# A change to a kernel

A Trainium2 kernel in raw Bass. Each change is traced through the code before it is run; then its result is given, and at the end why.

## The inputs

The reference program's inputs, by name, type and shape:

~~~text
x: float32 [12500, 48]
src: int32 [200000]
dst: int32 [200000]
edge_attr_32: float32 [200000, 32]
edge_attr_48: float32 [200000, 48]
L0_gnn_W1: float32 [128, 128]
L0_gnn_b1: float32 [128]
L0_gnn_W2: float32 [128, 48]
L0_gnn_b2: float32 [48]
L1_gnn_eps: float32 [1]
~~~

## The kernel

This version passes the check below. Parts that the changes do not touch are left out, as marked.

~~~python
import math
from contextlib import ExitStack
import concourse.bass as bass
from concourse import mybir
F32 = mybir.dt.float32
F32R = mybir.dt.float32r
I32 = mybir.dt.int32
U32 = mybir.dt.uint32
ALU = mybir.AluOpType
ACT = mybir.ActivationFunctionType
AX = mybir.AxisListType
N = 12500
D = 48
DE = 32
H = 128
E = 200000
P = 128
TILES = 4
GE = P * TILES
UNROLL = 4
WIN = 48
GROUPS = -(-E // GE)
ITERS = -(-GROUPS // UNROLL)
LAST = GROUPS - 1 - (ITERS - 1) * UNROLL
SLOTS = ITERS * UNROLL
EPAD = SLOTS * GE
HALVES = SLOTS // 2
CHUNKS = 10
CN = N // CHUNKS
CB = 10
NP = CN // CB
PAIRS = SLOTS // 2
PARTS = 2
RING = 8
TALL = P // 2
HB = CB // 2
PIECES = 2 * CHUNKS
EARLY = CHUNKS - 1
NORM_ITER = ITERS - 1 - 2 * EARLY
ACCW = P * ITERS
XROWS = N + 1
TROWS = -(-(XROWS + P) // P) * P
NORM_EPS = 1e-5
PLACED = 3
BANKS = 4
SPLIT_X = 8
FIRST_PICK, LAST_PICK = SPLIT_X + PIECES // 2 + 1, 2 * (ITERS - 4)
SPLIT_X1 = LAST_PICK + 2
LAST_HALVES = ((EARLY - 1, 1), (EARLY, 1))
ROUND = 1.5 * 2 ** 23
FIRST = 4
LISTED, SPLITS = 4, 4
SRC_AT = PIECES * HB * D - SLOTS * TILES
def plan(rates, last_group):
    picks, units, done, begun = [], {}, 0, None
    for s, rate in rates:
        units[s] = []
        for n in range(math.ceil(done), math.ceil(done + rate)):
            at, end = s + (n - done) / rate, s + (n + 1 - done) / rate
            if n % CHUNKS == 0:
                begun = at
            units[s].append((n // CHUNKS, n % CHUNKS))
            if n % CHUNKS == CHUNKS - 1:
                select = math.ceil(end - 0.38)
                picks.append((select + 1, math.floor(begun - 1.9), select))
        done += rate
    kept = [p for p in picks if p[0] <= last_group]
    return kept, {s: [(q, c) for q, c in u if q < len(kept)] for s, u in units.items()}
def plan_pairs(first, last):
    picks, units = [], {}
    for s in range(first, last - 2, 4):
        for begin, end in ((s, s), (s + 1, s + 1), (s + 2, s + 3)):
            q, each = len(picks), CHUNKS // (end - begin + 1)
            for step in range(begin, end + 1):
                units[step] = [(q, (step - begin) * each + c) for c in range(each)]
            picks.append((2 * (end + 2) + 1, begin - 1, end + 1))
    return picks, units
AHEAD = 2
PLAN0, PRODUCTS0 = plan_pairs(FIRST_PICK, LAST_PICK)
PICK0_OF = {group: q for q, (group, _, _) in enumerate(PLAN0)}
PLAN, PRODUCTS = plan([(s, 10 if s < 0 else 8 if s < UNROLL * NORM_ITER else 7) for s in range(-AHEAD, GROUPS)], GROUPS - 1)
PICK_OF = {group: q for q, (group, _, _) in enumerate(PLAN)}
assert len(PICK_OF) == len(PLAN) and UNROLL * LISTED <= SLOTS and SLOTS % SPLITS == 0
assert CHUNKS * NP * CB == N and NP <= P and ACCW >= N and ITERS <= P and CB * D <= GE and WIN + D + DE == P
assert TROWS // P * D <= ACCW and UNROLL * GE <= SRC_AT
assert all(HB * D * (i - NORM_ITER + 1) <= SRC_AT + UNROLL * TILES * i for i in range(NORM_ITER, ITERS))
def build(nc, x, xT, src_tiles, dst_tiles, dst_groups, e32, e48, w1, w2, b1, b2, eps, ident, iota, center, normed,
          src_rows, src_columns, places, earlier, spare, out):
    ctx = ExitStack()
    with ctx:
        def sb(name, shape, dt=F32):
            return ctx.enter_context(nc.sbuf_tensor(name, shape, dt))
        def pb(name, shape, dt=F32):
            return ctx.enter_context(nc.psum_tensor(name, shape, dt))
        def sem(name):
            return ctx.enter_context(nc.semaphore(name))
        def sems(name, n):
            return [sem(f"{name}{k}") for k in range(n)]
        rows_dram = nc.dram_tensor("rows_dram", (SLOTS, P), F32, kind="Internal").ap()
        x1_dram = nc.dram_tensor("x1_dram", (N, D), F32, kind="Internal").ap()
        table = [nc.dram_tensor(f"table{n}_dram", (TROWS, D), F32, kind="Internal").ap() for n in range(2)]
        ident_sb = sb("ident_sb", [P, P])
        iota_sb = sb("iota_sb", [P, WIN])
        center_sb = sb("center_sb", [TALL + D, D])
        w1_dst = sb("w1_dst", [D, H])
        w2_sb = sb("w2_sb", [H, D])
        b1_sb = sb("b1_sb", [H, 1])
        b2_sb = sb("b2_sb", [P, D])
        res_scale = sb("res_scale", [P, 1])
        norm_eps = sb("norm_eps", [P, 1])
        root_eps = sb("root_eps", [P, 1])
        zeros = sb("zeros", [D, 1])
        ones = sb("ones", [ITERS, P])
        low = sb("low", [ITERS, UNROLL])
        high = sb("high", [ITERS, UNROLL])
        base = sb("base", [ITERS, UNROLL])
        wide = sb("wide", [ITERS, UNROLL])
        normed_sb = sb("normed_sb", [ITERS, 1])
        late = sb("late", [ITERS, UNROLL])
        base_row = sb("base_row", [1, SLOTS], I32)
        n_wide = sb("n_wide", [1, 1])
        n_wide_i = sb("n_wide_i", [1, 1], I32)
        rel = sb("rel", [P, SLOTS, TILES])
        dst_t = rel[:, :, :].rearrange("p g t -> p (g t)").bitcast(I32)
        idx = sb("idx", [P, 2, TILES], U32)
        edge = sb("edge", [P, RING, TILES, P])
        e48_sb = sb("e48_sb", [P, UNROLL, TILES, D])
        x_win = sb("x_win", [D, UNROLL, TALL])
        w_edge = sb("w_edge", [P, UNROLL, H])
        edgeT = sb("edgeT", [P, UNROLL, GE])
        hT = sb("hT", [H, 2, GE])
        pre1 = sb("pre1", [P, UNROLL, TILES, D])
        msg = sb("msg", [P, UNROLL, TILES, D])
        places_sb = sb("places_sb", [NP, CHUNKS])
        at_place = sb("at_place", [NP, PLACED, CHUNKS, P], F32R)
        place_row = sb("place_row", [NP, PLACED, P])
        col_place = sb("col_place", [P, SLOTS])
        spread = col_place[0:ITERS, :].rearrange("p (q c) -> p q c", c=UNROLL)
        col_rest = sb("col_rest", [P, SLOTS])
        picked = sb("picked", [P, D, CB])
        x1_parts = sb("x1_parts", [NP, CHUNKS, PARTS, CB * D], F32R)
        acc = sb("acc", [P, ACCW])
        zero_table = acc[:, 0:TROWS // P * D]
        staged = acc[TALL:TALL + D, 0:CN]
        feats = sb("feats", [NP, PIECES, HB * D])
        resid_sb = sb("resid_sb", [P, PIECES * HB * D])
        resid = resid_sb[0:NP, :].rearrange("p (c n) -> p c n", c=PIECES)
        dst_g = resid_sb[0:ITERS, 0:UNROLL * GE].bitcast(I32)
        rows_sb = resid_sb[0:SLOTS // SPLITS, 0:SPLITS * P]
        src_all = resid_sb[:, SRC_AT:SRC_AT + SLOTS * TILES].bitcast(U32)
        square = sb("square", [NP, 2, HB * D])
        mean = sb("mean", [NP, PIECES, HB])
        var = sb("var", [NP, PIECES, HB])
        std = sb("std", [NP, PIECES, HB])
        rstd = sb("rstd", [NP, PIECES, HB])
        dst_idx = sb("dst_idx", [P, TILES], U32)
        dst_f = sb("dst_f", [P, TILES])
        w_full = sb("w_full", [P, H])
        earlier_sb = sb("earlier_sb", [P, P])
        spare_sb = sb("spare_sb", [P, 1])
        same = picked[:, :, :].rearrange("p f k -> p (f k)")[:, 0:P]
        same_earlier = picked[:, :, :].rearrange("p f k -> p (f k)")[:, P:2 * P]
        n_earlier = sb("n_earlier", [P, 1])
        to_spare = sb("to_spare", [P, 1])
        target = sb("target", [P, 1], U32)
        addend = sb("addend", [P, D])
        ps_t = [pb(f"ps_t{k}", [P, GE]) for k in range(2)]
        ps_h = [pb(f"ps_h{k}", [H, GE]) for k in range(2)]
        ps_as = pb("ps_as", [P, H + WIN])
        ps_a = [ps_as[0:WIN, 0:H], ps_as[TALL:TALL + WIN, 0:H]]
        ps_s = [ps_as[0:D, H:H + WIN], ps_as[TALL:TALL + D, H:H + WIN]]
        ps_out = pb("ps_out", [P, 2 * TILES * D + CHUNKS])
        ps_m = ps_out[:, 0:2 * TILES * D].rearrange("p (g t f) -> p g t f", g=2, t=TILES)
        ps_iota = ps_out[:, 0:WIN]
        ps_places = ps_out[0:NP, 2 * TILES * D:]
        ps_nodes = pb("ps_nodes", [P, GE])
        ps_early = pb("ps_early", [P, CB * D])[:, :]
        ps_picked = [ps[:, 0:CB * D] for ps in (*ps_h, *ps_t)]
        ps_rows = ps_nodes[0:SLOTS // SPLITS, 0:SPLITS * P]
        ps_row, ps_merged = ps_t[1][:, 0:P], ps_h[1][:, 0:D]
        s_dst_g = sem("s_dst_g")
        s_dst_t = sem("s_dst_t")
        s_ident = sem("s_ident")
        s_normed = sem("s_normed")
        s_const = sem("s_const")
        s_set = sem("s_set")
        s_table = sem("s_table")
        s_spread = sem("s_spread")
        s_wide = sem("s_wide")
        s_windows = sem("s_windows")
        s_n_wide = sem("s_n_wide")
        s_known = sem("s_known")
        s_prologue = sem("s_prologue")
        s_general = sem("s_general")
        s_passed = sem("s_passed")
        s_xT = sem("s_xT")
        s_x = sem("s_x")
        s_x1 = sem("s_x1")
        s_out = sem("s_out")
        s_iota = sem("s_iota")
        s_first_src = sem("s_first_src")
        s_src = sem("s_src")
        s_listed = sem("s_listed")
        s_rows_x = sem("s_rows_x")
        s_turned = sem("s_turned")
        s_rows = sem("s_rows")
        s_rows_dram = sem("s_rows_dram")
        s_rel = sem("s_rel")
        s_dst_again = sem("s_dst_again")
        N_CONST = 16
        def layer_sems(n):
            per_slot = {"edges": RING // 2, "window": UNROLL, "rows": RING, "row": PLACED}
            counts = ("onehot", "awin", "stat", "trans", "edgeT", "pre", "h", "msgp", "sum", "msg", "seg", "acc",
                      "parts", "zeroed", "places", "ten", "picked", "staged", "nodes",
                      "resid", "square", "var", "std", "rstd", "norm")
            return {**{w: sems(f"s{n}_{w}", k) for w, k in per_slot.items()}, **{w: sem(f"s{n}_{w}") for w in counts}}
        def general_sems(n):
            counts = ("zeroed", "table", "idx", "edges", "dst", "rows", "trans", "edgeT", "pre", "h", "msgp", "sum",
                      "msg", "row", "same", "merged", "addend", "added", "step")
            return {w: sem(f"g{n}_{w}") for w in counts}
        S0, S1 = layer_sems(0), layer_sems(1)
        G0, G1 = general_sems(0), general_sems(1)
        block = ctx.enter_context(nc.Block())
        def wait_group(eng, s, i, u, back=0):
            if UNROLL * i + u - back < 0:
                return
            eng.wait_ge(s, i * UNROLL + (u - back + 1))
        def wait_count(eng, s, h, per, n):
            if isinstance(h, int) and per * h + n <= 0:
                return
            eng.wait_ge(s, h * per + n)
        def peeled(eng, body, count):
            body(0)
            with eng.Fori(1, count) as i:
                body(i)
        def chunk_of(i):
            late = i - NORM_ITER
            return divmod(late, 2) if 0 <= late < 2 * EARLY else None
        def layer(body, tail):
            for g in range(GROUPS + tail):
                i, u = divmod(g, UNROLL)
                body(i, u, chunk_of(i), chunk_of(i - 1))
        def layer_by_pairs(body):
            for p in range(HALVES + 3):
                body(p)
        def pair(p):
            return [g for g in (2 * p, 2 * p + 1) if p >= 0 and g < GROUPS]
        def wait_for(eng, s, g):
            if g >= 0:
                eng.wait_ge(s, g + 1)
        def piece_at(p, back):
            if p - back == 2 * ITERS - 5:
                return EARLY - 1, 1
            late = (p - back) // 2 - NORM_ITER
            return divmod(late, 2) if (p - back) % 2 == 0 and 0 <= late < 2 * EARLY - 1 else None
        def is_group(i, u):
            return 0 <= i * UNROLL + u < GROUPS
        def number(piece, after=0):
            return piece[0] * 2 + (piece[1] + after)
        def gathered(S, g):
            return TILES - 1 if g in (PICK_OF if S is S1 else PICK0_OF) else TILES
        def landed(S, g):
            return 16 * sum(gathered(S, k) for k in range(g % RING, g + 1, RING))
        def turns(q):
            return q // PLACED + 1
        def groups_of(i):
            return range(LAST + 1 if last_iteration(i) else UNROLL)
        def first_iteration(i):
            return isinstance(i, int) and i == 0
        def last_iteration(i):
            return isinstance(i, int) and i == ITERS - 1
        def first_nodes(eng, held, name, i):
            fresh = [eng.alloc_register(f"{name}{i}_{u}") for u in range(UNROLL)]
            eng.load(fresh, base_row[0:1, i * UNROLL:(i + 1) * UNROLL])
            values = [eng.snap(r, donate=True).with_bounds(min_val=0, max_val=N - WIN) for r in fresh]
            for r in held:
                eng.free_register(r)
            held[:] = fresh
            return values
        def by_width(eng, general, windowed):
            eng.wait_ge(s_known, 2)
            wide_groups = eng.value_load(n_wide_i[0:1, 0:1], min_val=0, max_val=SLOTS)
            with eng.If(wide_groups > 0):
                general()
            with eng.Else():
                windowed()
        def one(t, piece):
            return t[:, bass.ds(number(piece), 1)]
        def nodes_in_psum(piece):
            bank = ps_early if piece in LAST_HALVES else ps_nodes
            return bank[0:NP, 0:HB * D].unsqueeze(1)
        def chunks_of(nodes):
            return nodes.rearrange("p (c h) n -> p c (h n)", h=2)
        def by_chunk(sums):
            return sums[0:D, 0:N].rearrange("d (c n) -> d c n", c=CHUNKS)
        def by_node(dram):
            return dram.rearrange("(c p k) f -> p c (k f)", c=CHUNKS, p=NP)
        def store_chunk(sp, n, c):
            S, dram, nodes, done = ((S0, x1_dram, feats, s_x1), (S1, out, resid, s_out))[n]
            sp.wait_ge(S["norm"], number((c, 1), 1))
            sp.dma_start(by_node(dram)[:, bass.ds(c, 1)], chunks_of(nodes)[:, bass.ds(c, 1)]).then_inc(done, 16)
        @block.sync
        def _(sp):
            def load_e32(done, half, slot):
                sp.dma_start(edge[:, slot:slot + 2, :, 2 * D:P].rearrange("p g t f -> p (g t) f"),
                             e32[bass.ds(half, 1), :, :].rearrange("a p (t f) -> (a p) t f", f=DE)).then_inc(done, 16)
            def load_e48(done, half, slot):
                sp.dma_start(e48_sb[:, slot:slot + 2, :, :].rearrange("p g t f -> p (g t f)"),
                             e48[bass.ds(half, 1), :, :].rearrange("a p n -> (a p) n")).then_inc(done, 16)
            first = FIRST * UNROLL * TILES
            sp.dma_start(src_all[:, 0:first], src_tiles[:, 0:first]).then_inc(s_first_src, 16)
            sp.dma_start(dst_g, dst_groups).then_inc(s_dst_g, 16)
            sp.dma_start(dst_t, dst_tiles).then_inc(s_dst_t, 16)
            held = []
            def load_row(S, q, group):
                if q >= PLACED:
                    sp.wait_ge(S["places"], q - PLACED + 1)
                sp.dma_start(place_row[:, q % PLACED, :], rows_dram[group:group + 1, :].to_broadcast([NP, P])).then_inc(S["row"][q % PLACED], 16)
            def load_rows(steps):
                for q, (group, find, _) in enumerate(PLAN):
                    if find in steps:
                        load_row(S1, q, group)
            starts = []
            def loads0(p):
                i = p // 2
                if p % 2 == 0:
                    starts[:] = first_nodes(sp, held, "first", i)
                if p == 2 * LISTED + 6:
                    sp.wait_ge(s_rows, 1)
# ... lines 330 to 340 left out
                if p in (4, 6):
                    for k in range(CHUNKS // 2 * (p // 2 - 2), CHUNKS // 2 * (p // 2 - 1)):
                        sp.dma_start(chunks_of(feats)[:, k:k + 1], by_node(x[0:N, :])[:, k:k + 1]).then_inc(s_rows_x, 16)
                stored = i - NORM_ITER - 6
                if p % 2 == 1 and stored >= 0 and stored % 2 == 0:
                    store_chunk(sp, 0, stored // 2)
            def loads1(i, c):
                for h in range(2):
                    wait_group(sp, S1["sum"], i, 2 * h + 1, back=UNROLL)
                    load_e48(S1["edges"][h], i * 2 + h, 2 * h)
                    if not first_iteration(i):
                        load_rows(range(i * UNROLL + 2 * h - 2, i * UNROLL + 2 * h))
                if first_iteration(i):
                    for k in range((ITERS - 1 - NORM_ITER - 6) // 2 + 1, CHUNKS):
                        store_chunk(sp, 0, k)
                    load_rows(range(-1, 2))
                if c is not None:
                    store_chunk(sp, 1, c)
            def loads_and_stores():
                for i in range(1, ITERS):
                    stored = i - NORM_ITER - 3
                    loads1(i, stored // 2 if stored >= 0 and stored % 2 == 0 else None)
            def windowed():
                loads0(0)
                loads0(1)
                sp.wait_ge(S0["window"][UNROLL - 1], 16)
                for c in range(CHUNKS):
                    sp.dma_start(by_chunk(acc)[:, bass.ds(c, 1), :], by_chunk(xT)[:, bass.ds(c, 1), :]).then_inc(s_xT, 16)
                first = FIRST * UNROLL * TILES
                sp.dma_start(src_all[:, first:], src_tiles[:, first:]).then_inc(s_src, 16)
                for p in range(2, HALVES):
                    loads0(p)
                sp.wait_ge(S0["places"], len(PLAN0))
                load_rows(range(-UNROLL, -1))
                loads1(0, None)
# ... lines 376 to 380 left out
            def general_layer(G, n):
                def loads(h):
                    wait_count(sp, G["added"], h, 32 * TILES, 0)
                    sp.dma_start(idx[:, 0:2, :].rearrange("p g t -> p (g t)"),
                                 src_tiles[:, bass.ds(h * 2 * TILES, 2 * TILES)]).then_inc(G["idx"], 16)
                    (load_e48 if n else load_e32)(G["edges"], h, 0)
                sp.wait_ge(G["zeroed"], 1)
                sp.dma_start(table[n].rearrange("(p r) f -> p (r f)", p=P), zero_table).then_inc(G["table"], 16)
                peeled(sp, loads, HALVES)
                sp.wait_ge(G["added"], 16 * TILES * SLOTS)
                sp.wait_ge(G["table"], 16)
                sp.dma_start(chunks_of(resid), by_node(table[n][0:N, :])).then_inc(G["table"], 16)
# ... lines 393 to 408 left out
        def _(pool):
            def gather(cols, rows_of, index, done):
                pool.indirect_dma_start(out=cols, out_offset=None, in_=rows_of,
                                        in_offset=bass.IndirectOffsetOnAxis(ap=index, axis=0)).then_inc(done, 16)
            def src_of(i, u, t):
                return src_all[:, (i * UNROLL + u) * TILES + t:(i * UNROLL + u) * TILES + t + 1]
            def gathers(S, rows_of, read, i):
                for u in groups_of(i):
                    g = i * UNROLL + u
                    wait_for(pool, S[read], g - RING)
                    pool.sem_inc(s_passed, 1)
                    for t in range(gathered(S, g)):
                        gather(edge[:, g % RING, t, D:2 * D], rows_of, src_of(i, u, t), S["rows"][g % RING])
            pool.wait_ge(s_first_src, 16)
            gathers(S0, x, "trans", 0)
            def windowed():
                def others(S, rows_of, read):
                    for i in range(1, ITERS):
                        if S is S0 and i == FIRST:
                            pool.wait_ge(s_src, 16)
                        gathers(S, rows_of, read, i)
                others(S0, x, "trans")
                pool.wait_ge(s_x1, 16 * CHUNKS)
                gathers(S1, x1_dram, "sum", 0)
                others(S1, x1_dram, "sum")
            def general_layer(G, n):
                def steps(h):
                    for u in range(2):
# ... lines 437 to 439 left out
                        for t in range(TILES):
                            gather(edge[:, u, t, D:2 * D], x1_dram if n else x, idx[:, u, t:t + 1], G["rows"])
                            if n == 0:
                                gather(edge[:, u, t, 0:D], x, dst_idx[:, t:t + 1], G["rows"])
# ... lines 444 to 451 left out
            def general():
                for u in range(UNROLL):
                    pool.wait_ge(S0["rows"][u], 16 * TILES)
                general_layer(G0, 0)
                pool.wait_ge(s_x1, 16 * CHUNKS)
                general_layer(G1, 1)
            by_width(pool, general, windowed)
        @block.scalar
        def _(act):
# ... lines 461 to 470 left out
            def squares(S, slot, centred):
                nc.scalar.activation(square[:, slot:slot + 1, :], centred, ACT.Square).then_inc(S["square"], 1)
            def deviations(S, c):
                act.wait_ge(S["var"], number(c, 1))
                nc.scalar.activation(one(std, c), one(var, c), ACT.Sqrt, bias=norm_eps[0:NP, :], scale=1.0 / D).then_inc(S["std"], 1)
            def squares_of_sums(n, S, c):
                act.wait_ge(S["resid" if n else "nodes"], number(c, 1))
                squares(S, c[1], one(resid, c) if n else nodes_in_psum(c))
            def stage(S, i, c):
                act.wait_ge(S["acc"], i * UNROLL)
                nc.scalar.activation(staged[:, :].unsqueeze(1), by_chunk(acc)[:, bass.ds(c, 1), :], ACT.Copy).then_inc(S["staged"], 1)
# ... lines 482 to 498 left out
            def steps1(i, u, c, before):
                if before is not None and u == 1:
                    squares_of_sums(1, S1, before)
                if is_group(i, u):
                    wait_group(act, S1["sum"], i, u)
                    nc.scalar.activation(msg[:, u, :, :], pre1[:, u, :, :], ACT.Relu).then_inc(S1["msg"], 1)
                if c is not None and c[1] == 0 and u == 2:
                    stage(S1, i, c[0])
                if before is not None and u == 2:
                    deviations(S1, before)
            def windowed():
                for n, S in ((0, S0), (1, S1)):
                    if n == 0:
                        layer_by_pairs(steps0)
                        act.wait_ge(S0["msg"], GROUPS)
                        nc.scalar.activation(ps_iota, iota_sb[:, :], ACT.Copy).then_inc(s_iota, 1)
                    else:
                        layer(steps1, 0)
                    for h in range(2):
                        squares_of_sums(n, S, (EARLY, h))
                    for h in range(2):
                        deviations(S, (EARLY, h))
            def norm(S):
                for m in range(PIECES + 1):
                    if m < PIECES:
                        if m >= 2:
                            act.wait_ge(S["var"], m - 1)
                        act.wait_ge(S["resid"], m + 1)
                        squares(S, m % 2, one(resid, divmod(m, 2)))
                    if m >= 1:
                        deviations(S, divmod(m - 1, 2))
            def general_steps0(h):
                for u in range(2):
                    wait_count(act, G0["trans"], h, 2, u + 1)
                    nc.scalar.activation(edgeT[:, 0, :], ps_t[0][:, :], ACT.Copy).then_inc(G0["edgeT"], 1)
                    wait_count(act, G0["pre"], h, 2, u + 1)
                    nc.scalar.activation(hT[:, 0, :], ps_h[0][:, :], ACT.Relu, bias=b1_sb[:, :]).then_inc(G0["h"], 1)
            def general_steps1(h):
                for u in range(2):
                    wait_count(act, G1["sum"], h, 2, u + 1)
                    nc.scalar.activation(msg[:, 0, :, :], pre1[:, 0, :, :], ACT.Relu).then_inc(G1["msg"], 1)
            def general():
                peeled(act, general_steps0, HALVES)
                norm(S0)
                peeled(act, general_steps1, HALVES)
                norm(S1)
# ... lines 545 to 549 left out
        def _(pe):
# ... lines 551 to 558 left out
            def sum_messages(S, g):
                if S is S1 and g % 2 == 0:
                    wait_for(pe, S["acc"], g - 1)
                wait_for(pe, S["msg"], g)
                for t in range(TILES):
                    last = nc.tensor.matmul(ps_s[g % 2], lhsT=msg[:, g % UNROLL, t, :], rhs=edge[:, g % RING, t, 0:WIN],
                                            start=(t == 0), stop=(t == TILES - 1))
                last.then_inc(S["seg"], 1)
            def output_layer(g):
                wait_for(pe, S0["h"], g)
                for t in range(TILES):
                    last = nc.tensor.matmul(ps_m[:, g % 2, t, :], lhsT=hT[:, g % 2, t * P:(t + 1) * P], rhs=w2_sb[:, :],
                                            start=True, stop=True)
                last.then_inc(S0["msgp"], 1)
            def turn_places():
                n = SLOTS // SPLITS
                pe.wait_ge(s_listed, 1)
                for k in range(SPLITS):
                    last = nc.tensor.transpose(ps_rows[:, k * P:(k + 1) * P], col_place[:, k * n:(k + 1) * n], ident_sb[:, :])
                last.then_inc(s_turned, 1)
            def transposes(g):
                pe.wait_ge(S0["rows"][g % RING], landed(S0, g))
                for t in range(TILES):
                    if t == 1:
                        pe.wait_ge(S0["window"][g % UNROLL], 16 * (g // UNROLL) + 16)
                    last = nc.tensor.transpose(ps_t[g % 2][:, t * P:(t + 1) * P], edge[:, g % RING, t, :], ident_sb[:, :])
                last.then_inc(S0["trans"], 1)
            def edges_there(p):
                pe.wait_ge(S0["edges"][p % (RING // 2)], 16 * (p // (RING // 2)) + 16)
            def steps0(p):
                if pair(p):
# ... lines 590 to 594 left out
                    for g in pair(p):
                        transposes(g)
                    wait_for(pe, *((S0["stat"], 2 * p - 1) if p < 4 else (S0["acc"], 2 * p - 7)))
                    first = 2 * p % UNROLL
                    nc.tensor.matmul(ps_as[:, 0:H], lhsT=x_win[:, first:first + 2, :].rearrange("d g n -> d (g n)"), rhs=w1_dst[:, :],
                                     start=True, stop=True).then_inc(S0["awin"], 1)
                else:
                    wait_for(pe, S0["acc"], 2 * p - 7)
                for g in pair(p - 3):
# ... lines 604 to 624 left out
                if c is not None:
                    pe.wait_ge(S0["staged"], c[0] + 1)
                    if c == (EARLY - 1, 1):
                        pe.wait_ge(S0["picked"], 2 * len(PLAN0))
                    elif c != (0, 0):
                        pe.wait_ge(S0["norm"], number(c))
                    to_nodes(S0, staged, c)
            def steps1(i, u, c, before):
                if u % 2 == 0:
                    for back in (2, 1):
                        if is_group(i, u - back):
                            sum_messages(S1, i * UNROLL + u - back)
                if before is not None and u == 0:
                    pe.wait_ge(S1["staged"], before[0] + 1)
                    to_nodes(S1, staged, before)
                pick_rows(S1, PRODUCTS.get(i * UNROLL + u, ()), ps_picked)
            def pick_rows(S, products, banks):
                for q, c in products:
                    if c == 0:
                        if S is S0 and q > 0:
                            pe.wait_ge(S["picked"], 2 * q - 1)
                        pe.wait_ge(S["places"], q + 1)
                    for part in range(PARTS):
                        last = nc.tensor.matmul(banks[q % len(banks)], lhsT=at_place[:, q % PLACED, c, :], rhs=x1_parts[:, c, part, :],
                                                start=(c == 0 and part == 0), stop=(c == CHUNKS - 1 and part == PARTS - 1))
                    if c == CHUNKS - 1:
                        last.then_inc(S["ten"], 1)
            def to_nodes(S, sums, c):
                for k in range(HB):
                    first = c[1] * HB + k
                    last = nc.tensor.matmul(nodes_in_psum(c)[:, 0, k * D:(k + 1) * D], lhsT=sums[:, first:first + (NP - 1) * CB + 1:CB],
                                            rhs=center_sb[0:D, :] if c[0] == EARLY else center_sb[TALL:TALL + D, :], start=True, stop=True)
                last.then_inc(S["nodes"], 1)
            def last_to_nodes(S):
                pe.wait_ge(S["acc"], GROUPS)
                for h in range(2):
                    pe.wait_ge(S["resid" if S is S1 else "norm"], 2 * EARLY - 1 + h)
                    to_nodes(S, acc[0:D, EARLY * CN:N], (EARLY, h))
            def windowed():
                layer_by_pairs(steps0)
                last_to_nodes(S0)
                pe.wait_ge(S0["parts"], 2 * PARTS * PIECES)
                for step in range(-AHEAD, 0):
                    pick_rows(S1, PRODUCTS[step], ps_picked)
                layer(steps1, 2)
                last_to_nodes(S1)
            def merge_tiles(G, h, u):
                for t in range(TILES):
                    n = u * TILES + t
                    wait_count(pe, G["dst"], h, 2, u + 1)
                    wait_count(pe, G["same"], h, 2 * TILES, n)
                    nc.tensor.transpose(ps_row, dst_f[:, t:t + 1].to_broadcast([P, P]), ident_sb[:, :]).then_inc(G["row"], 1)
                    wait_count(pe, G["addend"], h, 2 * TILES, n)
                    wait_count(pe, G["msg"], h, 2, u + 1)
                    wait_count(pe, G["same"], h, 2 * TILES, n + 1)
                    nc.tensor.matmul(ps_merged, lhsT=same[:, :], rhs=msg[:, 0, t, :], start=True, stop=True).then_inc(G["merged"], 1)
            def general_steps0(h):
                for u in range(2):
                    pe.wait_ge(G0["edges"], h * 16 + 16)
                    wait_count(pe, G0["rows"], h, 64 * TILES, (u + 1) * 32 * TILES)
                    for t in range(TILES):
                        last = nc.tensor.transpose(ps_t[0][:, t * P:(t + 1) * P], edge[:, u, t, :], ident_sb[:, :])
                    last.then_inc(G0["trans"], 1)
                    wait_count(pe, G0["edgeT"], h, 2, u + 1)
                    nc.tensor.matmul(ps_h[0][:, :], lhsT=w_full[:, :], rhs=edgeT[:, 0, :], start=True, stop=True).then_inc(G0["pre"], 1)
                    wait_count(pe, G0["h"], h, 2, u + 1)
                    for t in range(TILES):
                        last = nc.tensor.matmul(ps_m[:, 0, t, :], lhsT=hT[:, 0, t * P:(t + 1) * P], rhs=w2_sb[:, :], start=True, stop=True)
                    last.then_inc(G0["msgp"], 1)
                    merge_tiles(G0, h, u)
            def general_steps1(h):
                for u in range(2):
                    merge_tiles(G1, h, u)
            def general():
                pe.wait_ge(s_known, 2)
                peeled(pe, general_steps0, HALVES)
                peeled(pe, general_steps1, HALVES)
            by_width(pe, general, windowed)
        @block.vector
        def _(dve):
            def linked(s):
                count = [0]
                def link(ins):
                    count[0] += 1
                    ins.then_inc(s, 1)
                    dve.wait_ge(s, count[0])
                return link
# ... lines 712 to 739 left out
            link(nc.vector.tensor_scalar(res_scale[:, :], res_scale[:, :], 2.0, None, ALU.add))
            def list_places(step):
                places = col_place[:, 0:SLOTS]
                src_col = src_all.rearrange("p (g t) -> p g t", t=TILES)[:, :, TILES - 1]
                if step == 0:
                    dve.wait_ge(s_first_src, 16)
                    dve.wait_ge(s_src, 16)
                    link(nc.vector.tensor_scalar(places, src_col, 1.0 / CB, 0.5 / CB - 0.5, ALU.mult, ALU.add))
                elif step == 1:
                    link(nc.vector.tensor_scalar(places, places, ROUND, None, ALU.add))
                elif step == 2:
                    link(nc.vector.tensor_scalar(col_rest[:, :], places, -ROUND, -float(CB), ALU.add, ALU.mult))
                else:
                    nc.vector.tensor_tensor(col_rest[:, :], col_rest[:, :], src_col, ALU.add).then_inc(s_listed, 1)
            def onehots(S, g, numbers):
                nc.vector.tensor_tensor(edge[:, g % RING, :, 0:WIN], numbers.unsqueeze(1).to_broadcast([P, TILES, WIN]),
                                        rel[:, g:g + 1, :].rearrange("p g t -> p (g t)").unsqueeze(2)
                                        .to_broadcast([P, TILES, WIN]), ALU.is_equal).then_inc(S["onehot"], 1)
            starts, held = [], []
            def accumulate(S, g):
                if g % UNROLL == 0:
                    starts[:] = first_nodes(dve, held, S["acc"].name, g // UNROLL)
                first = starts[g % UNROLL]
                if S is S1 or g % 2 == 1:
                    wait_for(dve, S["acc"], g - 1)
                if S is S1:
                    wait_for(dve, S["seg"], g)
                nc.vector.tensor_tensor(acc[0:D, bass.ds(first, WIN)], acc[0:D, bass.ds(first, WIN)], ps_s[g % 2], ALU.add).then_inc(S["acc"], 1)
            def add_b2(done, slot):
                nc.vector.tensor_tensor(msg[:, slot, :, :], ps_m[:, slot % 2, :, :], b2_sb[:, :].unsqueeze(1).to_broadcast([P, TILES, D]),
                                        ALU.add).then_inc(done, 1)
            def offset_messages(p):
                if pair(p):
                    wait_for(dve, S0["msgp"], pair(p)[-1])
                for q, (_, find, _) in enumerate(PLAN0):
                    if find == p + 2:
                        find_places(S0, q)
                for g in pair(p):
                    add_b2(S0["msg"], g % UNROLL)
            def place_windows(p):
                if not pair(p - 3):
                    wait_for(dve, S0["awin"], p)
                for g in pair(p):
                    nc.vector.tensor_copy(w_edge[0:WIN, g % UNROLL, :], ps_a[g % 2]).then_inc(S0["stat"], 1)
            def zero_sums(read, c, pieces=1):
                dve.wait_ge(read, c * pieces + pieces)
                nc.vector.tensor_copy(by_chunk(acc)[:, bass.ds(c, 1), :], zeros[:, :].unsqueeze(1).to_broadcast([D, 1, CN])).then_inc(S0["zeroed"], 1)
            def steps0(p):
                for q, (_, _, select) in enumerate(PLAN0):
                    if select == p:
                        select_rows(S0, PLAN0, q, [ps_early])
                if p == 3:
# ... lines 792 to 798 left out
                if 2 * LISTED <= p < 2 * LISTED + 2:
                    for step in range(2):
                        list_places(2 * (p - 2 * LISTED) + step)
                for g in pair(p + 1):
                    onehots(S0, g, iota_sb[:, :])
# ... lines 804 to 815 left out
                for m in range(2 * EARLY):
                    if p == (2 * ITERS + 1 if m == 2 * EARLY - 1 else max(SPLIT_X1 + m // 3, 2 * (NORM_ITER + m) + 6)):
                        split(divmod(m, 2), PIECES)
            def find_places(S, q):
                dve.wait_ge(S["row"][q % PLACED], 16 * turns(q))
                nc.vector.tensor_tensor(at_place[:, q % PLACED, :, :], place_row[:, q % PLACED, :].unsqueeze(1).to_broadcast([NP, CHUNKS, P]),
                                        ps_places.unsqueeze(2).to_broadcast([NP, CHUNKS, P]), ALU.is_equal).then_inc(S["places"], 1)
            def select_rows(S, picks, q, banks):
                group = picks[q][0]
                if q > 0:
                    dve.wait_ge(S["picked"], 2 * q)
                dve.wait_ge(S["ten"], q + 1)
                nc.vector.scalar_tensor_tensor(picked[:, :, :].rearrange("p f k -> p k f"),
                                               iota_sb[:, 0:CB].unsqueeze(2).to_broadcast([P, CB, D]),
                                               col_rest[:, group:group + 1], banks[q % len(banks)].rearrange("p (k f) -> p k f", f=D),
                                               ALU.is_equal, ALU.mult).then_inc(S["picked"], 1)
                dve.wait_ge(S["picked"], 2 * q + 1)
                nc.vector.tensor_reduce(edge[:, group % RING, TILES - 1, D:2 * D], picked[:, :, :], AX.X, ALU.add).then_inc(S["picked"], 1)
            def picks_of_step(step):
                for q, (_, _, select) in enumerate(PLAN):
                    if select == step:
                        select_rows(S1, PLAN, q, ps_picked)
                for q, (_, find, _) in enumerate(PLAN):
                    if find == step:
                        find_places(S1, q)
            def steps1(i, u, c, before):
# ... lines 842 to 862 left out
            def as_nodes(t):
                return t.rearrange("p c (k f) -> p (c k) f", f=D)
            def flat(t):
                return t.rearrange("p c k -> p (c k)")
            def over_features(t):
                return flat(t).unsqueeze(2).to_broadcast([NP, HB, D])
            def add_residual(S, c):
                dve.wait_ge(S["nodes"], number(c, 1))
                nc.vector.scalar_tensor_tensor(one(resid, c), one(feats, c), res_scale[0:NP, :], nodes_in_psum(c),
                                               ALU.mult, ALU.add).then_inc(S["resid"], 1)
            def sum_squares(S, c):
                dve.wait_ge(S["square"], number(c, 1))
                nc.vector.tensor_reduce(flat(one(var, c)), as_nodes(square[:, c[1]:c[1] + 1, :]), AX.X, ALU.add).then_inc(S["var"], 1)
            def divide(S, c, centred, nodes):
                dve.wait_ge(S["std"], number(c, 1))
                nc.vector.reciprocal(one(rstd, c), one(std, c)).then_inc(S["rstd"], 1)
                dve.wait_ge(S["rstd"], number(c, 1))
                nc.vector.tensor_tensor(as_nodes(one(nodes, c)), centred, over_features(one(rstd, c)), ALU.mult).then_inc(S["norm"], 1)
            def in_psum(c):
                return as_nodes(nodes_in_psum(c))
            def in_resid(c):
                return as_nodes(one(resid, c))
            def split(c, done_before):
                x1, done = one(feats, c), S0["parts"]
                part = [x1_parts[:, bass.ds(c[0], 1), a, c[1] * HB * D:(c[1] + 1) * HB * D] for a in range(PARTS)]
                if done_before:
                    dve.wait_ge(S0["norm"], number(c, 1))
                nc.vector.tensor_scalar(part[0], x1, 0.0, None, ALU.add).then_inc(done, 1)
                dve.wait_ge(done, (done_before + number(c)) * PARTS + 1)
                nc.vector.tensor_tensor(part[1], x1, part[0].bitcast(F32), ALU.subtract).then_inc(done, 1)
# ... lines 893 to 917 left out
            def general_layer(G, S, n, link):
                per_half = [0]
                def steps(h):
                    count = [0]
                    def step(ins):
                        count[0] += 1
                        ins.then_inc(G["step"], 1)
                        wait_count(dve, G["step"], h, per_half[0], count[0])
                    for u in range(2):
                        dst_of = dst_t[:, bass.ds(h * (2 * TILES) + u * TILES, TILES)]
                        if n == 0:
                            step(nc.vector.tensor_scalar(dst_idx[:, :], dst_of, 0.0, None, ALU.add))
                        nc.vector.tensor_scalar(dst_f[:, :], dst_of, 0.0, None, ALU.add).then_inc(G["dst"], 1)
                        if n == 0:
                            wait_count(dve, G["msgp"], h, 2, u + 1)
                            add_b2(G["msg"], 0)
                        else:
                            dve.wait_ge(G["edges"], h * 16 + 16)
                            wait_count(dve, G["rows"], h, 32 * TILES, (u + 1) * 16 * TILES)
                            nc.vector.tensor_tensor(pre1[:, 0, :, :], edge[:, u, :, D:2 * D], e48_sb[:, u, :, :], ALU.add).then_inc(G["sum"], 1)
                        for t in range(TILES):
# ... lines 939 to 942 left out
                            wait_count(dve, G["same"], h, 2 * TILES, m + 1)
                            step(nc.vector.tensor_tensor(same_earlier[:, :], same[:, :], earlier_sb[:, :], ALU.mult))
                            step(nc.vector.tensor_reduce(n_earlier[:, :], same_earlier[:, :], AX.X, ALU.add))
                            step(nc.vector.tensor_tensor(to_spare[:, :], spare_sb[:, :], dst_f[:, t:t + 1], ALU.subtract))
                            step(nc.vector.scalar_tensor_tensor(to_spare[:, :], n_earlier[:, :], 0.0, to_spare[:, :], ALU.is_gt, ALU.mult))
                            wait_count(dve, G["added"], h, 32 * TILES, 16 * m)
                            step(nc.vector.tensor_tensor(target[:, :], to_spare[:, :], dst_f[:, t:t + 1], ALU.add))
                            wait_count(dve, G["merged"], h, 2 * TILES, m + 1)
                            nc.vector.tensor_copy(addend[:, :], ps_merged).then_inc(G["addend"], 1)
                    per_half[0] = count[0]
                def center(c):
                    r, f, m = one(resid, c), one(feats, c), one(mean, c)
                    if n == 0:
                        link(nc.vector.tensor_tensor(r, r, f, ALU.add))
                    else:
                        link(nc.vector.scalar_tensor_tensor(r, f, res_scale[0:NP, :], r, ALU.mult, ALU.add))
                    link(nc.vector.tensor_reduce(flat(m), as_nodes(r), AX.X, ALU.add))
                    link(nc.vector.tensor_scalar(m, m, 1.0 / D, None, ALU.mult))
                    nc.vector.tensor_tensor(as_nodes(r), as_nodes(r), over_features(m), ALU.subtract).then_inc(S["resid"], 1)
# ... lines 962 to 964 left out
                for m in range(PIECES + 1):
# ... lines 966 to 968 left out
                    if m >= 1:
                        last = divmod(m - 1, 2)
                        divide(S, last, in_resid(last), resid if n else feats)
            def general():
                link = linked(s_general)
                dve.sem_inc(s_rel, 1)
                dve.wait_ge(s_x, 16)
                dve.wait_ge(s_dst_again, 16)
                general_layer(G0, S0, 0, link)
                dve.wait_ge(s_x1, 16 * CHUNKS)
                general_layer(G1, S1, 1, link)
            by_width(dve, general, windowed)
def kernel(**inputs):
# ... lines 982 to 986 left out
    def padded_rows(a, rows, fill):
        out = np.full((rows,) + a.shape[1:], fill, a.dtype)
        out[:a.shape[0]] = a
        return out
    def by_halves(a):
        f = a.shape[1]
        a = padded_rows(a, EPAD, 0).reshape(HALVES, 2, P, TILES * f)
        return np.ascontiguousarray(a.transpose(0, 2, 1, 3)).reshape(HALVES, P, 2 * TILES * f)
    def by_tiles(a, fill):
        a = padded_rows(a, EPAD, fill).reshape(SLOTS, P, TILES)
        return np.ascontiguousarray(a.transpose(1, 0, 2)).reshape(P, SLOTS * TILES)
    picked_src = np.ascontiguousarray(by_tiles(src, 0).reshape(P, PAIRS, 2, TILES)[:, :, 1, TILES - 1])
    arrays = {
# ... lines 1000 to 1012 left out
        "iota": np.tile(np.arange(WIN, dtype=np.float32), (P, 1)),
        "center": (np.eye(D) - 1.0 / D).astype(np.float32),
        "normed": (np.clip((np.arange(ITERS) - NORM_ITER) // 2 + 1, 0, EARLY) * np.float32(CN)).astype(np.float32).reshape(ITERS, 1),
        "src_rows": padded_rows(np.ascontiguousarray(picked_src.T), PAIRS + 1, 0),
        "src_columns": picked_src,
# ... lines 1018 to 1022 left out
    args = [nc.dram_tensor(k, a.shape, mybir.dt.from_np(a.dtype), kind="ExternalInput").ap() for k, a in arrays.items()]
    out = nc.dram_tensor("out", (N, D), F32, kind="ExternalOutput").ap()
# ... lines 1025 to 1027 left out
~~~

## The check

Each version is built for the chip and then run in the instruction-level simulator with its race detector on. The run must end, and the outputs must be finite and agree with the reference within bounds. A version can fail by a data race, a semaphore race, a deadlock, NaN or inf, wrong values, a read of memory that it has not written, or a refusal by the build. The simulator fills memory that was never written with NaN and refuses most reads of bytes that still belong to an earlier tile. The race detector takes semaphore waits and drains, with what follows from them, as order. Queue order serves between TensorE's matmuls and transposes, except in the row-tile case below; on another engine it does not order a compute instruction's write after an earlier compute instruction's read, whatever the distance. It also counts as data races, when nothing orders them, two engines on one PSUM bank and 32-partition quadrant, reads included; two matmuls from different row tiles of one tiling mode into one bank and quadrant; and two Pool instructions in which different Q7 cores both read or both write the same 16 partitions, the cores being counted from each operand's start partition. A wait on an engine's compute instruction covers its earlier compute instructions. Most reads of SBUF or PSUM bytes last written under another tensor's name are refused, padding included.

## Change 1, to the kernel above

~~~diff
--- before.py
+++ after.py
@@ -62,23 +62,20 @@
             units[s].append((n // CHUNKS, n % CHUNKS))
             if n % CHUNKS == CHUNKS - 1:
                 select = math.ceil(end - 0.38)
-                picks.append((select + 1, math.floor(begun - 1.9), select))
+                picks.append((select + 1, math.floor(begun - 1.5), select))
         done += rate
     kept = [p for p in picks if p[0] <= last_group]
     return kept, {s: [(q, c) for q, c in u if q < len(kept)] for s, u in units.items()}
 def plan_pairs(first, last):
     picks, units = [], {}
-    for s in range(first, last - 2, 4):
-        for begin, end in ((s, s), (s + 1, s + 1), (s + 2, s + 3)):
-            q, each = len(picks), CHUNKS // (end - begin + 1)
-            for step in range(begin, end + 1):
-                units[step] = [(q, (step - begin) * each + c) for c in range(each)]
-            picks.append((2 * (end + 2) + 1, begin - 1, end + 1))
+    for step in range(first, last):
+        units[step] = [(len(picks), c) for c in range(CHUNKS)]
+        picks.append((2 * (step + 2) + 1, step - 1, step + 1))
     return picks, units
 AHEAD = 2
 PLAN0, PRODUCTS0 = plan_pairs(FIRST_PICK, LAST_PICK)
 PICK0_OF = {group: q for q, (group, _, _) in enumerate(PLAN0)}
-PLAN, PRODUCTS = plan([(s, 10 if s < 0 else 8 if s < UNROLL * NORM_ITER else 7) for s in range(-AHEAD, GROUPS)], GROUPS - 1)
+PLAN, PRODUCTS = plan([(s, 10 if s < 0 else 9 if s < UNROLL * NORM_ITER else 8) for s in range(-AHEAD, GROUPS)], GROUPS - 1)
 PICK_OF = {group: q for q, (group, _, _) in enumerate(PLAN)}
 assert len(PICK_OF) == len(PLAN) and UNROLL * LISTED <= SLOTS and SLOTS % SPLITS == 0
 assert CHUNKS * NP * CB == N and NP <= P and ACCW >= N and ITERS <= P and CB * D <= GE and WIN + D + DE == P
~~~

### Trace

1. The diff, hunk by hunk.
- `plan`: the find step becomes `math.floor(begun - 1.5)`, was 1.9. This touches `at_place`, `place_row`, S1 `row`/`places`.
- `plan_pairs`: one pick per pair-step over `range(first, last)`. Touches `ps_early`, `at_place`, `edge[..., 3, D:2D]`, the S0 gather counts and `picked`/`ten`.
- `PLAN` rates: 9 and 8 products a step instead of 8 and 7. Touches `ps_picked`, S1 gather counts and `PICK_OF`.

2. Constants. GROUPS = 391, ITERS = 98, SLOTS = 392, HALVES = 196, EARLY = 9, NORM_ITER = 79, FIRST_PICK = 19, LAST_PICK = 188, SPLIT_X1 = 190. Layer 0 formerly had s = 19, 23, ..., 183, so 126 picks, the last with end = 186. Now steps 19..187 give 169 picks with group 2·step+5 (43, 45, ..., 379), find step−1, select step+1. Every group number is distinct and below 391.

3. Does `ps_early` get overwritten while it is read? The PE waits `S["picked"] >= 2 * q - 1` before pick q, which is the `scalar_tensor_tensor` of pick q−1, the only reader of the bank while the layer-0 picks run. That instruction runs at the top of DVE step (step_q − 1) + 1 = step_q and waits `ten >= q` from PE step step_q − 1. The dependency runs PE 19, DVE 20, PE 20, DVE 21, with no cycle. Single-step neighbours s, s+1 already had this shape.

4. Is `at_place[q % 3]` free when pick q+3 is found? `find_places` waits only for the row. For q = 3 (step 22) find is 21; pick 0 was selected at DVE step 20 with `ten >= 1`. `offset_messages` runs the find at DVE step 21 or later if its hidden argument is p−2 or p−3. For the last pick, q = 168: find 186, and q = 165 (step 184) was selected at 185. Either way the DVE has already waited for the old reader.

5. `place_row` in layer 0: `load_row` waits `places >= q - 2`, then overwrites. The find of q−3 used to be four steps before that of q and is now three. Could the SP stall too early? The call sits in the omitted part of `loads0`. No race is possible, because the wait is inside `load_row`. If the row is issued k steps ahead of the find, the SP at step p waits for the DVE at about p+k−3, so a k of 1 or 2 asks only for past steps. The value of k is not printed; a small residual risk remains.

6. Edge data and gather counts in layer 0. `gathered` and `landed` both come from `PICK0_OF`, so the pool issues 3 gathers and the PE waits for 48 per picked visit. Group 43 sits in slot 3: visits 3, 11, 19, 27, 35 with 64 each and then 48, total 368, on both sides. The reduce writes `edge[3, 3, 48:96]` at DVE step 20. `onehots` of pair 21 follows at the same DVE step, and the transposes run at PE step 21. The relation select → group = 2·select+3 is the same for every old pick. The exact PE wait lies in omitted lines of `steps0`, whose distance is untouched.

7. End of layer 0. The last pick is at step 187, selected at 188. `split` begins at p = 190 and overwrites `x1_parts`, after the DVE waited `ten >= 169` at 188. `to_nodes` for (8, 1) uses `ps_early` and waits `picked >= 2 * len(PLAN0)` = 338. That piece belongs to p − back = 191, past 188, so the wait can be met. The SP's later wait on `len(PLAN0)` is met likewise.

8. Layer 1 plan by hand. Picks 0 and 1 fill steps −2 and −1. For q ≥ 2, begun = 10(q−2)/9. (find, select, group): q0 (−4, −1, 0); q1 (−3, 0, 1); q2 (−2, 1, 2); q3 (−1, 2, 3); q4 (0, 3, 4); q5 (1, 5, 6); q6 (2, 6, 7); q7 (4, 7, 8); q8 (5, 8, 9); q9 (6, 9, 10); q10 (7, 10, 11). Groups are distinct, so the length assertion holds.

9. Is `at_place` free in layer 1? `picks_of_step` selects first and finds after, so select(q−3) ≤ find(q) is needed. q3: −1 ≤ −1. q4: 0 ≤ 0. q5: 1 ≤ 1. q6: 2 ≤ 2. q7: 3 ≤ 4. q8: 5 ≤ 5. In general, at rate 9, find = floor(b − 1.5) and select(q−3) = ceil(b − 2.602); an interval of 1.102 always holds an integer. At rate 8 its length is 1.38. Hence the order is closed by `dve.wait_ge(S["ten"], q + 1)` in each select. An offset of 1.9 would have failed here at rate 9, so the change to 1.5 carries weight.

10. The rate boundary at s = 316. done = 2864. q284 selects 315, q285 316, q286 (315.556 to 316.75) 317, q287 (316.75 to 318) 318. Finds: q287 315, q288 316, q289 317, q290 floor(320.5 − 1.5) = 319. Each is at or after select(q−3): 315, 316, 317, 318. Division by 8 is exact, so rounding does not move 319.

11. PSUM banks in layer 1. For S1 the PE has no `picked` wait; it relies on `places >= q + 1`. Bank q % 4 was last read by the select of q−4, which is earlier in DVE order than `find_places(q)`; a wait on that instruction covers its predecessors. q4 writes bank 0: find 0 follows select(q0) at −1. The other banks being read differ from the one written.

12. Does a later find make a cycle? Formerly the find was always two steps before the first product; now q7 starts in PE step 5 (5.556) with find 4. The PE at step 5 therefore waits for the DVE at step 4. PE step 4 has already issued the sums of groups 2 and 3. An accumulation delayed by at least one step needs no later PE step. For even s the sums of s−2 and s−1 precede `pick_rows`. The exact delay is in omitted lines of `steps1`, not assumed faulty. Selects needing the same PE step (end 3.333, select 3) match the old ends with fraction .25.

13. Row loads in layer 1. The initial `range(-UNROLL, -1)` takes q0..q2 without a wait. `range(-1, 2)` takes q3, q4, q5; q5 waits `places >= 3`, the find at −2. For i = 1, h = 0, find 2 is q6, waiting `places >= 4`, the find at −1. All precede what the SP blocks on. `row` counts follow `turns(q)`, one load per q.

14. Values. Each pick still accumulates ten chunks by two parts, first `start`, last `stop`, and `col_rest` covers every group. Only which tile comes from products changes.

15. Weighing. No fault is found. The riskiest access is `find_places` rewriting `at_place[q % 3]` in layer 1 with no slack, closed by select-before-find and the `ten` wait. The hidden row-load lead of layer 0 and the DVE step order leave some deadlock risk. Forecast: the version should pass.

Verdict before the run: it passes the check (chance of passing: 77 in 100).

### Result

The version passed the check. It also gave the right result on a Trainium2 chip.

## Why change 1 passed

A near version failed with a data race:

~~~text
RaceCondition: Single-core race (core 0)
WRITE(at_place) without proper synchronization with prior op READ(at_place) which is PE instruction #8895, but this WRITE is only synchronized with PE instructions through #8893.
Prior Instruction I-28547 :  PE Matmult out=[dt.float32@ps_h1_set:[[512, 128], [1, 480]]] in=[dt.float32r@x1_parts_set+6240:[[9600, 125], [1, 480]], dt.float32r@at_place_set+3328:[[3840, 125], [1, 128]]] start_tensor_calc=False stop_tensor_calc=False tile_size=(128, 128) tile_position=(0, 0) 
[cut]
~~~

From that version to this one:

~~~diff
--- before.py
+++ after.py
@@ -63,5 +63,5 @@
             if n % CHUNKS == CHUNKS - 1:
                 select = math.ceil(end - 0.38)
-                picks.append((select + 1, math.floor(begun - 1.9), select))
+                picks.append((select + 1, math.floor(begun - 1.5), select))
         done += rate
     kept = [p for p in picks if p[0] <= last_group]
~~~

The tightest place is `at_place[:, q % PLACED, :, :]` in layer 1. With three slots, `find_places` for q overwrites the slot that pick q−3's matmuls read. No wait in `find_places` covers those reads. The cover is `dve.wait_ge(S["ten"], q + 1)` in `select_rows` of q−3, and `picks_of_step` runs selects before finds, so select(q−3) must not be later than find(q).

At rate 9 a pick lasts 10/9 steps, so select(q−3) is the ceiling of begun − 2.602. With `math.floor(begun - 1.5)` the interval is 1.102 long and always holds an integer; at rate 8 it is 1.38. With `begun - 1.9` it is 0.702 and can miss. Pick 5 ends at 4.444 and is selected at 5. Pick 8 begins at 6.667, so 1.9 finds it at step 4 and 1.5 at step 5.

The near version's message names `at_place_set+3328`, which is slot 2, chunk 6; `x1_parts_set+6240` is chunk 6, part 1; and `ps_h1` is bank 1. Slot 2 and bank 1 fit q = 5, likely the reader, with find(8) the likely writer. The changed line removes exactly that overlap. The slot arithmetic comes from the code, and the need for a wait across engines from the check.

The trace in hindsight. Step 9 decided it, deriving the 1.102 interval and predicting that 1.9 fails at rate 9; the near run bears this out. Recounted: 169 layer-0 picks, the finds and selects of steps 8 and 10, and 2864 products at step 316 all hold. 

The row-load lead in step 5, the argument of `offset_messages` in step 4, the PE wait in step 6 and the accumulation delay in step 12 rested on left-out lines. The pass settles these for the simulator: no deadlock or race arose there. The right result on the chip was reported separately.

To carry over. When a product schedule is made faster over a rotating buffer whose overwrite has no wait of its own, recompute for every rate and at the rate boundary that the step holding the old reader's wait is not later than the step that overwrites.
